# A change to a kernel

A Trainium2 kernel in raw Bass. Each change is traced through the code before it is run; then its result is given, and at the end why.

## The inputs

The reference program's inputs, by name, type and shape:

~~~text
x: float32 [128, 64, 128]
ctx_1024: float32 [128, 64, 128]
L0_xattn_Wq: float32 [128, 128]
L0_xattn_Wk: float32 [128, 128]
L0_xattn_Wv: float32 [128, 128]
L0_xattn_Wo: float32 [128, 128]
L0_ffn_W1: float32 [8, 128, 512]
L0_ffn_b1: float32 [8, 512]
L0_ffn_W2: float32 [8, 512, 128]
L0_ffn_b2: float32 [8, 128]
L0_ffn_Wr: float32 [128, 8]
L0_ffn_br: float32 [8]
L0_ffn_gamma: float32 [128]
L0_ffn_beta: float32 [128]
~~~

## The kernel

This version passes the check below. Parts that the changes do not touch are left out, as marked.

~~~python
from contextlib import ExitStack
import numpy as np
import concourse.bass as bass
from concourse import mybir
F32 = mybir.dt.float32
F32R = mybir.dt.float32r
BF16 = mybir.dt.bfloat16
I32 = mybir.dt.int32
ALU = mybir.AluOpType
ACT = mybir.ActivationFunctionType
AX = mybir.AxisListType
NB, S, D = 128, 64, 128
H, HD = 16, 8
E, F = 8, 512
FC = F // 128
SCALE = HD ** -0.5
EPS = 1e-5
MASKED = -1e30
NT = NB // 2
NP = NT // 2
GB = 8
HALF = GB // 2 * S
MAXBLK = (2 * NB + (GB - 1) * E) // GB
SLOTS = (MAXBLK + 1) * GB
NOBATCH = NB
def ge(eng, sem, n):
    if isinstance(n, int) and n <= 0:
        return
    eng.wait_ge(sem, n)
LOGIT, EXPW, PROB, TIE, CAND, PICK1, REST, PICK2, CWR, SEL, POS, SLOT = range(12)
def settle(eng, sem):
    eng.wait_ge(sem, 1)
def build(nc, x, ctxT, wq, wk, wv, wo, w1, b1, w2, b2, wr, br, gamma, beta, out):
    es = ExitStack()
    with es:
        def sb(name, shape, dt=F32):
            return es.enter_context(nc.sbuf_tensor(name, shape, dt))
        def sem(name):
            return es.enter_context(nc.semaphore(name))
        X = sb("x_res", [128, NT, D])
        ZT = sb("zT", [128, (NB + GB) * S])
        YT = sb("yT", [128, (NB + GB) * S])
# ... lines 43 to 45 left out
        B2A = sb("b2_all", [E, D])
        WR = sb("wr", [128, E])
        BR = sb("br", [128, E])
        GAM = sb("gamma_bc", [128, D])
        BET = sb("beta_bc", [128, D])
        WQ = sb("wq", [128, D])
        WK = sb("wk", [128, D])
        WV = sb("wv", [128, 2, D // 2])
        WO = sb("wo", [128, D])
        WOZ = sb("wo_half", [128, 2, D])
        ident = sb("ident", [128, 128])
# ... lines 57 to 60 left out
        jmask = sb("mask_j", [128, 4])
        r2mask = sb("mask_r2", [128, 2])
        minus_half = sb("minus_half", [128, 4])
        minus_one = sb("minus_one", [128, 4])
        eps = sb("eps", [128, 4])
        ones = sb("ones", [128, 128])
        before = sb("before", [128, 128])
        iota_e = sb("iota_e", [128, E])
        iota_s = sb("iota_slot", [128, SLOTS])
        iota_f = sb("iota_slot_of_block", [128, SLOTS])
        IOT = sb("iota_int", [128, SLOTS], I32)
        bcol = sb("batch_minus_filler", [128, 2])
        CT = sb("ctxT_pair", [128, 2, 256])
        XN = sb("xn", [128, 2, D])
        XK = sb("xnT_and_kT", [128, 512])
        QR = sb("q_by_row_group", [128, 2, 4, 4, S])
        KM = sb("k_by_head", [128, 2, 4, 4, S])
        VM = sb("v_blocks", [128, 2, 4, 8, 2, HD])
        SS = sb("scores_shifted", [128, 2, 512])
        PP = sb("probs", [128, 4, 512])
        PT = sb("probsT", [128, 2, 512])
        AT = sb("attnT", [128, 2, 2, 128])
        MX = sb("row_max", [128, 2, 8])
        SM = sb("row_sum", [128, 2, 8])
        RC = sb("row_sum_recip", [128, 2, 8])
# ... lines 86 to 93 left out
        ZZ = sb("z_pair", [128, 2, D])
        ZS = sb("z_sums", [128, NB])
        RL = sb("router", [128, 12, E])
        RV = sb("router_cols", [128, 16])
        CWT = sb("combine_T", [E, 128 + 8])
        NE1 = sb("expert_counts", [E, 4])
        NEI = sb("expert_counts_int", [E, 2], I32)
        NEB = sb("expert_blocks_bc", [E, 128])
        STI = sb("block_starts_int", [128, E + 1], I32)
        IDX = sb("slot_batch_int", [1, SLOTS], I32)
        OH = PP[:, 2:4, 0:SLOTS]
        OHF = PP[:, 1, 0:SLOTS]
        CW = sb("slot_weight", [128, SLOTS])
        XR = PP[:, 0:1, :].rearrange("p a (h t) -> p (a h) t", h=2)
        XGH = sb("gather_hi", [128, 2, HALF], F32R)
        XGL = sb("gather_lo", [128, 2, HALF], F32R)
# ... lines 110 to 114 left out
        G = QR[:, :, :, :, :].rearrange("p a b c d -> p (a b c d)").rearrange("p (h c t) -> p h c t", h=2, c=FC)
        GH = sb("gelu_hi", [128, 2, FC, HALF], F32R)
        GL = sb("gelu_lo", [128, 2, FC, HALF], F32R)
        ST3 = sb("ln3_stats", [128, 4, 4, 6])
        MV3 = sb("ln3_mv", [128, 4, 4, 2])
        RS3 = sb("ln3_rstd", [128, 4, 4])
        NB3 = sb("ln3_shift", [128, 4, 4])
        CWX = ZT[0:E, 0:2048].rearrange("p (k t) -> p k t", k=4)
        YN = KM[:, :, :, :, :].rearrange("p a b c d -> p (a b c d)").rearrange("p (k m d) -> p k m d", k=4, m=4)
        bank = [es.enter_context(nc.psum_tensor(f"bank{n}", [128, 512], F32)) for n in range(8)]
        S_ps, T_ps, A_ps, J0, J1 = bank[0:2], bank[2:4], bank[4:6], bank[6], bank[7]
# ... lines 126 to 129 left out
        g_const, g_chain, v_setup, v_chain = sem("g_const"), sem("g_chain"), sem("v_setup"), sem("v_chain")
# ... lines 131 to 141 left out
        g_eps2, g_rs2, v_sh2, a_z, p_zt, a_zt, v_zs, g_xb = (sem("g_eps2"), sem("g_rstd2"), sem("v_shift2"),
                                                             sem("a_z"), sem("p_zT"), sem("a_zT"), sem("v_zsum"),
                                                             sem("g_x_plus_beta"))
        p_r, v_r, a_r, v_rt, a_yt = sem("p_route"), sem("v_route"), sem("a_route"), sem("v_top_two"), sem("a_yT")
        d_xr = [sem("d_gather_half0"), sem("d_gather_half1")]
        a_hi, g_lo = sem("a_gather_hi"), sem("g_gather_lo")
        a_whi, g_w0, v_w, v_b1 = (sem("a_weights_hi"), sem("g_weights_0_split"), sem("v_weights_split"),
                                  sem("v_b1_expert"))
        v_wl = sem("v_weights_lo_part")
        p_begun = sem("p_expert_begun")
        p_h, a_g, a_gh, v_gh, v_gl, g_gl, p_o, v_c = (sem("p_hidden"), sem("a_gelu"), sem("a_gelu_hi"),
                                                      sem("v_gelu_hi"), sem("v_gelu_lo"), sem("g_gelu_lo"),
                                                      sem("p_ffn_out"), sem("v_combined"))
        p_y, v_bn3, v_mv3, g_eps3, g_rs3, g_nb3 = (sem("p_y"), sem("v_bn3"), sem("v_mv3"), sem("g_eps3"),
                                                   sem("g_rstd3"), sem("g_shift3"))
        g_nb3a = sem("g_shift3_part")
        a_cw = sem("a_token_weights")
        a_yn, g_gam, v_out = sem("a_y_normed"), sem("g_gamma"), sem("v_out")
        block = es.enter_context(nc.Block())
        def load_values(engine, cells, least, most, unchecked=None):
            return nc.values_load_multi_w_load_instructions(cells, engines=(engine,), min_val=least, max_val=most,
                                                            skip_runtime_bounds_check_because=unchecked)[1]
        def expert_bounds(engine, e2):
            return load_values(engine, STI[0:1, bass.ds(2 * e2, 3)], 0, MAXBLK)
        def half_batches(engine, g, half):
            return load_values(engine, IDX[0:1, bass.ds(8 * g + 4 * half, 4)], 0, NB + GB - 1,
                               "a batch or filler by the one-hots")
        def hidden_bank(half, c):
            return bank[c if half == 0 else (4, 5, 0, 1)[c]]
        @block.sync
        def _(sp):
            def load_expert(w1e, w2e, par):
                sp.dma_start(W1R[:, par, :], w1e).then_inc(d_ex[par], 16)
                sp.dma_start(W2R[:, par, :].rearrange("p (c d) -> p c d", d=D),
                             w2e.rearrange("(c p) d -> p c d", p=128)).then_inc(d_ex[par], 16)
            def gather(g):
                for half in range(2):
                    b = half_batches(mybir.EngineType.SP, g, half)
                    sp.wait_ge(g_lo, 2 * g + (half + 1))
                    for k in range(4):
                        sp.dma_start(XR[:, half, S * k:S * k + S],
                                     ZT[:, bass.ds(b[k] * S, S)]).then_inc(d_xr[half], 16)
            def gather_experts(e2, more):
                bounds = expert_bounds(mybir.EngineType.SP, e2)
                for par in range(2):
                    if not more and par == 0:
                        sp.wait_ge(v_w, E - 1)
                        load_expert(w1[0], w2[0], 0)
                    elif more:
                        settle(sp, v_setup)
                        sp.wait_ge(v_w, 2 * e2 + (par + 1))
                        load_expert(w1[bass.ds(2 * e2 + (par + 2), 1)].rearrange("o p f -> (o p) f"),
                                    w2[bass.ds(2 * e2 + (par + 2), 1)].rearrange("o f d -> (o f) d"), par)
                    with sp.Fori(bounds[par], bounds[par + 1]) as g:
                        gather(g)
                return bounds[2]
            xv = x.rearrange("(t p) d -> p t d", p=128)
            sp.dma_start(X[:, 0:4, :], xv[:, 0:4, :]).then_inc(d_x, 16)
# ... lines 200 to 210 left out
            with sp.Fori(1, NP // 2 - 1) as i:
                sp.wait_ge(d_x, 16 * i + 16)
                sp.dma_start(X[:, bass.ds(i * 4 + 4, 4), :], xv[:, bass.ds(i * 4 + 4, 4), :]).then_inc(d_x, 16)
                for par in range(2):
                    sp.wait_ge(p_v, 2 * i + (par - 1))
                    sp.dma_start(CT[:, par, :], ctxT[:, bass.ds(i * 512 + par * 256, 256)]).then_inc(d_ct[par], 16)
            for par in range(2):
                sp.wait_ge(p_v, NP - 3 + par)
                sp.dma_start(CT[:, par, :], ctxT[:, 256 * (NP - 2 + par):256 * (NP - 1 + par)]).then_inc(d_ct[par], 16)
            for e in range(2):
                load_expert(w1[e], w2[e], e)
            sp.wait_ge(v_r, 5)
            sp.wait_ge(g_w0, 2)
            sp.wait_ge(a_zt, NP)
            with sp.Fori(0, E // 2 - 1) as e2:
                gather_experts(e2, True)
# ... lines 227 to 230 left out
            with sp.Fori(0, 4) as o:
                for k in range(4):
                    sp.wait_ge(v_out, o * 4 + (k + 1))
                    sp.dma_start(ov[:, bass.ds(o * 16 + 4 * k, 4), :], YN[:, k, :, :]).then_inc(d_out[k], 16)
            for k in range(4):
                sp.wait_ge(d_out[k], 80)
        @block.tensor
        def _(pe):
            def prep_xk(P, par):
                ge(pe, a_xn, P + 1)
                ge(pe, a_q, P)
                for k in range(2):
                    nc.tensor.transpose(J0[:, 128 * k:128 * k + 128], XN[:, k, :], ident[:, :])
                nc.tensor.matmul(J0[:, 256:512], WK[:, :], CT[:, par, :], start=True, stop=True).then_inc(p_xk, 1)
            def prep_q(P):
                ge(pe, a_xk, P + 1)
                nc.tensor.matmul(J0[:, 0:256], WQ[:, :], XK[:, 0:256], start=True, stop=True).then_inc(p_q, 1)
            def prep_v(P, par, x2_before):
                ge(pe, v_x2, x2_before)
                ge(pe, a_v, P)
                for b in range(4):
                    for j2 in range(2):
                        mm = nc.tensor.matmul(J1[64 * j2:64 * j2 + 64, 64 * b:64 * b + 64],
                                              CT[:, par, 64 * b:64 * b + 64], WV[:, j2, :], start=True, stop=True)
                mm.then_inc(p_v, 1)
# ... lines 256 to 269 left out
            def turn(i, k):
                U = 8 * i + k
                ge(pe, g_norm, U + 1)
                ge(pe, a_pt, U - 1)
                for b in range(4):
                    mm = nc.tensor.transpose(T_ps[k % 2][:, 128 * b:128 * b + 128],
                                             PP[:, k % 4, 128 * b:128 * b + 128], ident[:, :])
                mm.then_inc(p_t, 1)
            def attend(i, k):
                U, P, T, s, par = 8 * i + k, 2 * i + k // 4, 4 * i + k // 2, k % 4, k // 4 % 2
                if s == 0:
                    ge(pe, a_v, P + 1)
                if s % 2 == 0:
                    ge(pe, a_at, T - 1)
                ge(pe, a_pt, U + 1)
                for b in range(4):
                    mm = nc.tensor.matmul(A_ps[k // 2 % 2][32 * b:32 * b + 32, 128 * (k % 2):128 * (k % 2) + 128],
                                          VM[:, par, s, 2 * b:2 * b + 2, :, :].rearrange("p a b c -> p (a b c)"),
                                          PT[:, k % 2, 128 * b:128 * b + 128], start=True, stop=True)
                mm.then_inc(p_pv, 1)
            def project(T, t, z_before, v_before):
                ge(pe, a_at, T + 1)
                ge(pe, v_x2, T)
                ge(pe, a_zt, z_before)
                ge(pe, a_v, v_before)
                for b in range(2):
                    for r2 in range(2):
                        mm = nc.tensor.matmul(J1[64 * b:64 * b + 64, 0:D], AT[:, t, b, 64 * r2:64 * r2 + 64],
                                              WOZ[:, r2, :], start=(r2 == 0), stop=(r2 == 1))
                mm.then_inc(p_w, 1)
            def turn_z(P, x2_before):
                ge(pe, a_z, P + 1)
                ge(pe, v_x2, x2_before)
                if isinstance(P, int):
                    ge(pe, a_zt, P)
                for k in range(2):
                    mm = nc.tensor.transpose(J1[:, 128 * k:128 * k + 128], ZZ[:, k, :], ident[:, :])
                mm.then_inc(p_zt, 1)
# ... lines 308 to 347 left out
            pe.wait_ge(a_q, NP)
            nc.tensor.matmul(J0[:, 0:E], ZS[:, :], WR[:, :], start=True, stop=True).then_inc(p_r, 1)
            pe.wait_ge(v_r, 2)
            pe.wait_ge(a_zt, NP)
            nc.tensor.transpose(J1[0:E, 0:128], RL[:, CWR, :], ident[:, :])
            nc.tensor.matmul(A_ps[0][:, 0:E], before[:, :], RL[:, SEL, :], start=True, stop=True)
            nc.tensor.matmul(A_ps[1][0:E, 0:1], RL[:, SEL, :], ones[:, 0:1], start=True, stop=True).then_inc(p_r, 1)
            pe.wait_ge(v_r, 3)
            nc.tensor.matmul(J0[:, 0:E + 1], NEB[:, :], before[0:E, 0:E + 1], start=True, stop=True).then_inc(p_r, 1)
            pe.wait_ge(v_r, 4)
            nc.tensor.matmul(J0[0:1, 0:SLOTS], bcol[:, 0:1], OH[:, 0, :], start=True, stop=False)
            nc.tensor.matmul(J0[0:1, 0:SLOTS], bcol[:, 1:2], OHF, start=False, stop=True)
            nc.tensor.matmul(J1[:, 0:SLOTS], ones[:, :], OH[:, 1, :], start=True, stop=True).then_inc(p_r, 1)
            pe.nop().then_inc(p_h, 8)
            pe.nop().then_inc(p_o, 2)
            pe.wait_ge(v_r, 5)
            pe.wait_ge(g_w0, 2)
            with pe.Fori(0, E // 2) as e2:
                bounds = expert_bounds(mybir.EngineType.PE, e2)
                for par in range(2):
                    pe.wait_ge(v_w, 2 * e2 + (par + 1))
                    pe.nop().then_inc(p_begun, 1)
                    with pe.Fori(bounds[par], bounds[par + 1]) as g:
# ... lines 371 to 380 left out
                        for half in range(2):
                            pe.wait_ge(v_c, 8 * g + (4 * half + 4))
                            ps = bank[6 + half][:, 0:HALF]
                            for c in range(FC):
                                pe.wait_ge(v_gl if c % 2 == 0 else g_gl, 4 * g + (2 * half + c // 2 + 5))
                                cols = slice(128 * c, 128 * c + 128)
                                nc.tensor.matmul(ps, W2H[:, par, cols], GH[:, half, c, :], start=(c == 0), stop=False)
                                nc.tensor.matmul(ps, W2H[:, par, cols], GL[:, half, c, :], start=False, stop=False)
                                mm = nc.tensor.matmul(ps, W2L[:, par, cols], GH[:, half, c, :],
                                                      start=False, stop=(c == FC - 1))
                            mm.then_inc(p_o, 1)
            blocks = pe.value_load(STI[0:1, E:E + 1], min_val=1, max_val=MAXBLK)
            pe.wait_ge(v_c, 8 * blocks + 8)
            for t in range(NT):
                ge(pe, a_yn, t - 7)
                ps, k = bank[t % 8][:, 0:D], t // 4 % 4
                ge(pe, a_cw, t // 4 + 1)
                nc.tensor.matmul(ps, CWX[:, k, 128 * (t % 4):128 * (t % 4) + 128], B2A[:, :], start=True, stop=False)
                nc.tensor.matmul(ps, YT[:, 128 * t:128 * t + 128], ident[:, :],
                                 start=False, stop=True).then_inc(p_y, 1)
        @block.scalar
        def _(act):
            def prep_v(P, par):
                act.wait_ge(p_v, P + 1)
                ge(act, p_pv, 4 * P - 4)
                for j2 in range(2):
                    rows = slice(64 * j2, 64 * j2 + 64)
                    ins = nc.scalar.activation(VM[rows, par, :, :, j2, :].rearrange("p b g d -> p (b g) d"),
                                               J1[rows, 0:256].rearrange("p (n d) -> p n d", d=HD), ACT.Copy)
                    ins.then_inc(a_vh if j2 == 0 else a_v, 1)
            def prep_xk(P):
                act.wait_ge(p_xk, P + 1)
                ge(act, g_km, P)
                ge(act, p_q, P)
                nc.scalar.activation(XK[:, :], J0[:, :], ACT.Copy).then_inc(a_xk, 1)
            def prep_q(P, par):
                act.wait_ge(p_q, P + 1)
                ge(act, p_s, 4 * P - 4)
                for r in range(4):
                    rows = slice(32 * r, 32 * r + 32)
                    nc.scalar.activation(QR[rows, par, :, r, :], J0[rows, 0:256].rearrange("p (b q) -> p b q", q=S),
                                         ACT.Copy).then_inc(a_q if r == 3 else a_qp, 1)
            def norm1(P):
                act.wait_ge(v_sh1, P + 1)
                ge(act, p_xk, P)
                for k in range(2):
                    nc.scalar.activation(XN[:, k, :], X[:, bass.ds(2 * P + k, 1), :].rearrange("p o d -> p (o d)"),
                                         ACT.Identity, bias=SH1[:, k:k + 1],
                                         scale=RS1[:, k:k + 1]).then_inc(a_xnp if k == 0 else a_xn, 1)
            def norm2(P):
                act.wait_ge(v_sh2, P + 1)
                ge(act, p_zt, P)
                for k in range(2):
                    nc.scalar.activation(ZZ[:, k, :], X[:, bass.ds(2 * P + k, 1), :].rearrange("p o d -> p (o d)"),
                                         ACT.Identity, bias=SH2[:, k:k + 1],
                                         scale=RS2[:, k:k + 1]).then_inc(a_zp if k == 0 else a_z, 1)
            def keep_z(P):
                act.wait_ge(p_zt, P + 1)
                nc.scalar.activation(ZT[:, bass.ds(P * 256, 256)], J1[:, 0:256], ACT.Copy).then_inc(a_zt, 1)
# ... lines 440 to 486 left out
            def split_hi(loads, par):
                act.wait_ge(d_ex[par], 32 * loads)
                nc.scalar.activation(W1H[:, par, :], W1R[:, par, :], ACT.Copy).then_inc(a_whi, 1)
                nc.scalar.activation(W2H[:, par, :], W2R[:, par, :], ACT.Copy).then_inc(a_whi, 1)
            split_hi(1, 0)
            act.wait_ge(g_const, 3)
            act.wait_ge(a_zt, NP)
            nc.scalar.activation(YT[:, :], ZT[:, :], ACT.Copy).then_inc(a_yt, 1)
            act.wait_ge(v_r, 1)
            nc.scalar.activation(RL[:, EXPW, :], RL[:, LOGIT, :], ACT.Exp, bias=RV[:, 1:2]).then_inc(a_r, 1)
            act.wait_ge(v_rt, 1)
            nc.scalar.activation(RV[:, 9:10], RV[:, 8:9], ACT.Exp).then_inc(a_r, 1)
            act.nop().then_inc(a_g, 8)
            act.wait_ge(v_r, 5)
            def gather_hi(g, half):
                act.wait_ge(d_xr[half], 64 * g + 64)
                act.wait_ge(p_h, 8 * g + (4 * half + 4))
                nc.scalar.activation(XGH[:, half, :], XR[:, half, :], ACT.Copy).then_inc(a_hi, 1)
            nc.scalar.activation(RV[:, 15:16], RV[:, 9:10], ACT.Gelu)
            for half in range(2):
                gather_hi(0, half)
            with act.Fori(0, E // 2) as e2:
                bounds = expert_bounds(mybir.EngineType.Activation, e2)
                for par in range(2):
                    settle(act, v_setup)
                    act.wait_ge(p_o, 2 * bounds[par] + 2)
                    split_hi(e2 + (par + 1), 1 - par)
                    act.wait_ge(v_b1, 2 * e2 + (par + 1))
# ... lines 515 to 526 left out
            def token_weights(n, k):
                nc.scalar.activation(CWX[:, k, :].rearrange("p (b q) -> p b q", q=S),
                                     CWT[:, bass.ds(8 * n, 8)].unsqueeze(2).to_broadcast([E, 8, S]),
                                     ACT.Copy).then_inc(a_cw, 1)
            blocks = load_values(mybir.EngineType.Activation, STI[0:1, E:E + 1], 1, MAXBLK)[0]
            act.wait_ge(v_c, 8 * blocks + 8)
            act.wait_ge(g_lo, 2 * blocks + 4)
            token_weights(0, 0)
            with act.Fori(0, 4) as o:
                for k in range(4):
                    token_weights(4 * o + (k + 1), (k + 1) % 4)
                    act.wait_ge(g_nb3, 4 * o + (k + 1))
                    act.wait_ge(d_out[k], 16 * o + 16)
                    for m in range(4):
                        nc.scalar.activation(YN[:, k, m, :], bank[(4 * k + m) % 8][:, 0:D], ACT.Identity,
                                             bias=NB3[:, k, m:m + 1], scale=RS3[:, k, m:m + 1]).then_inc(a_yn, 1)
        @block.vector
        def _(dve):
            chain = [0]
            def link(ins):
                chain[0] += 1
                ins.then_inc(v_chain, 1)
                dve.wait_ge(v_chain, chain[0])
# ... lines 550 to 562 left out
            def shift1(P):
                dve.wait_ge(g_rs1, P + 1)
                nc.vector.scalar_tensor_tensor(SH1[:, :], MV1[:, :, 0], -1.0, RS1[:, :],
                                               ALU.mult, ALU.mult).then_inc(v_sh1, 1)
            def shift2(P, h):
                dve.wait_ge(g_rs2, P + 1)
                nc.vector.scalar_tensor_tensor(SH2[:, :], MV2[:, 2 * h:2 * h + 2, 0], -1.0, RS2[:, :],
                                               ALU.mult, ALU.mult).then_inc(v_sh2, 1)
            def residual(T):
                xt = X[:, bass.ds(T, 1), :].rearrange("p o d -> p (o d)")
                dve.wait_ge(p_w, T + 1)
                nc.vector.tensor_tensor(xt, J1[:, 0:D], xt, ALU.add).then_inc(v_x2, 1)
            def stats2(T, k):
                xt = X[:, bass.ds(T, 1), :].rearrange("p o d -> p (o d)")
                settle(dve, v_setup)
                dve.wait_ge(v_x2, T + 1)
                nc.vector.bn_stats(ST2[:, k, :], xt).then_inc(v_bn2, 1)
            def mean2(T, slot, k):
                settle(dve, v_setup)
                dve.wait_ge(v_bn2, T + 1)
                nc.vector.bn_aggr(MV2[:, slot, :], ST2[:, k, :]).then_inc(v_mv2, 1)
            def zsum(P):
                dve.wait_ge(a_zt, P + 1)
                nc.vector.reduce_sum(ZS[:, bass.ds(4 * P, 4)],
                                     ZT[:, bass.ds(256 * P, 256)].rearrange("p (b q) -> p b q", q=S),
                                     AX.X).then_inc(v_zs, 1)
# ... lines 589 to 651 left out
            def pick(w, onehot, top, least):
                link(nc.vector.reduce_max(RV[:, top:top + 1], RL[:, w, :], AX.X))
                link(nc.vector.tensor_scalar(RL[:, TIE, :], RL[:, w, :], RV[:, top:top + 1], None, ALU.is_equal))
                link(nc.vector.scalar_tensor_tensor(RL[:, CAND, :], RL[:, TIE, :], -float(E), iota_e[:, :],
                                                    ALU.mult, ALU.add))
                link(nc.vector.tensor_reduce(RV[:, least:least + 1], RL[:, CAND, :], AX.X, ALU.min))
                link(nc.vector.tensor_scalar(RL[:, onehot, :], RL[:, CAND, :], RV[:, least:least + 1], None,
                                             ALU.is_equal))
# ... lines 660 to 687 left out
            nc.vector.tensor_scalar(NEB[:, :], ones[0:E, :], NE1[:, 0:1], None, ALU.mult).then_inc(v_r, 1)
            dve.wait_ge(p_r, 3)
            link(nc.vector.tensor_copy(STI[:, :], J0[:, 0:E + 1]))
            link(nc.vector.scalar_tensor_tensor(RL[:, SLOT, :], J0[:, 0:E], float(GB), RL[:, POS, :],
# ... lines 692 to 695 left out
                link(nc.vector.tensor_scalar(OH[:, n, :], iota_s[:, :], RV[:, 13 + n:14 + n], None, ALU.is_equal))
            link(nc.vector.tensor_scalar(CW[:, :], OH[:, 0, :], RV[:, 11:12], None, ALU.mult))
            link(nc.vector.tensor_tensor(OH[:, 0, :], OH[:, 0, :], OH[:, 1, :], ALU.add))
            link(nc.vector.tensor_tensor(OHF, OH[:, 0, :], iota_f[:, :], ALU.mult))
            nc.vector.scalar_tensor_tensor(OH[:, 1, :], OH[:, 1, :], RV[:, 12:13], CW[:, :],
                                           ALU.mult, ALU.add).then_inc(v_r, 1)
            dve.wait_ge(v_r, 4)
            dve.wait_ge(p_r, 4)
            link(nc.vector.scalar_tensor_tensor(IDX[:, :], J0[0:1, 0:SLOTS], float(NOBATCH), iota_f[0:1, :],
                                                ALU.add, ALU.add))
            nc.vector.tensor_copy(CW[:, :], J1[:, 0:SLOTS]).then_inc(v_r, 1)
            dve.nop().then_inc(v_gl, 4)
            dve.nop().then_inc(v_c, 8)
            dve.nop().then_inc(v_w, 1)
            nc.vector.tensor_copy(B1E[:, 0, :], B1A[:, 0, :]).then_inc(v_b1, 1)
            dve.wait_ge(a_yt, 1)
            with dve.Fori(0, E // 2) as e2:
                bounds = expert_bounds(mybir.EngineType.DVE, e2)
                for par in range(2):
                    other = 1 - par
# ... lines 716 to 723 left out
                    with dve.Fori(bounds[par], bounds[par + 1]) as g:
# ... lines 725 to 732 left out
                        for half in range(2):
# ... lines 734 to 736 left out
                            for k in range(4):
                                yt = YT[:, bass.ds(b[k] * S, S)]
                                nc.vector.scalar_tensor_tensor(
                                    yt, bank[6 + half][:, S * k:S * k + S], CW[:, bass.ds(8 * g + (4 * half + k), 1)],
                                    yt, ALU.mult, ALU.add).then_inc(v_c, 1)
            def stats3(o, k):
                for m in range(4):
                    settle(dve, v_setup)
                    dve.wait_ge(p_y, 16 * o + (4 * k + m + 1))
                    nc.vector.bn_stats(ST3[:, k, m, :], bank[(4 * k + m) % 8][:, 0:D]).then_inc(v_bn3, 1)
                for m in range(4):
                    settle(dve, v_setup)
                    dve.wait_ge(v_bn3, 16 * o + (4 * k + m + 1))
                    nc.vector.bn_aggr(MV3[:, k, m, :], ST3[:, k, m, :]).then_inc(v_mv3, 1)
            def finish(o, k, T):
                dve.wait_ge(g_gam, 4 * o + (k + 1))
                nc.vector.tensor_tensor(YN[:, k, :, :], YN[:, k, :, :], X[:, bass.ds(T, 4), :],
                                        ALU.add).then_inc(v_out, 1)
            dve.wait_ge(g_xb, NP)
            stats3(0, 0)
            for k in range(1, 4):
                stats3(0, k)
                finish(0, k - 1, 4 * k - 4)
            with dve.Fori(1, 4) as o:
                for k in range(4):
                    stats3(o, k)
                    if k == 0:
                        dve.wait_ge(g_gam, 4 * o)
                        nc.vector.tensor_tensor(YN[:, 3, :, :], YN[:, 3, :, :], X[:, bass.ds(16 * o - 4, 4), :],
                                                ALU.add).then_inc(v_out, 1)
                    else:
                        finish(o, k - 1, 16 * o + (4 * k - 4))
            finish(3, 3, 60)
        @block.gpsimd
        def _(pool):
            chain = [0]
            def link(ins):
                chain[0] += 1
                ins.then_inc(g_chain, 1)
                pool.wait_ge(g_chain, chain[0])
            def keep(t, op, base, pattern, mult, fill=0.0):
                link(nc.gpsimd.affine_select(out=t, in_=t, compare_op=op, fill=fill, base=base, pattern=pattern,
                                             channel_multiplier=mult))
            for t, v in ((ident[:, :], 0.0), (cmask[:, :, :], 0.0), (grp8[:, :], 1.0), (grp16[:, :], 1.0),
                         (minus_half[:, :], -0.5), (minus_one[:, :], -1.0), (eps[:, :], EPS)):
                link(nc.gpsimd.memset(t, v))
            keep(ident[:, :], ALU.not_equal, 0, [[-1, 128]], 1, 1.0)
            link(nc.gpsimd.tensor_copy(identb[:, :], ident[:, :]))
# ... lines 785 to 791 left out
            def rstd(mv, rs, eps_sem, rs_sem, n):
                nc.gpsimd.tensor_tensor(rs, mv, eps[:, 0:rs.shape[-1]], ALU.add).then_inc(eps_sem, 1)
                pool.wait_ge(eps_sem, n)
                nc.gpsimd.tensor_tensor(rs, rs, minus_half[:, 0:rs.shape[-1]], ALU.pow).then_inc(rs_sem, 1)
            def rstd1(P):
                pool.wait_ge(v_mv1, 2 * P + 2)
                ge(pool, a_xn, P)
                rstd(MV1[:, :, 1], RS1[:, :], g_eps1, g_rs1, P + 1)
            def rstd2(P, h):
                pool.wait_ge(v_mv2, 2 * P + 2)
                ge(pool, a_z, P)
                rstd(MV2[:, 2 * h:2 * h + 2, 1], RS2[:, :], g_eps2, g_rs2, P + 1)
            def spread_k(P, par, batches):
                pool.wait_ge(a_xk, P + 1)
                ge(pool, p_s, 4 * P - 4)
                for b in batches:
                    ins = nc.gpsimd.tensor_tensor(KM[:, par, b, :, :],
                                                  XK[:, 256 + S * b:256 + S * b + S].unsqueeze(1)
                                                  .to_broadcast([128, 4, S]),
                                                  jmask[:, :].unsqueeze(2).to_broadcast([128, 4, S]), ALU.mult)
                    ins.then_inc(g_km if b == 3 else g_kmb, 1)
            def x_plus_beta(P, tile):
                pool.wait_ge(a_z, P + 1)
                xp = X[:, bass.ds(tile, 2), :]
                nc.gpsimd.tensor_tensor(xp, xp, BET[:, :].unsqueeze(1).to_broadcast([128, 2, D]),
                                        ALU.add).then_inc(g_xb, 1)
# ... lines 818 to 864 left out
            pool.wait_ge(a_whi, 2)
            nc.gpsimd.tensor_tensor(W1L[:, 0, :], W1R[:, 0, :], W1H[:, 0, :], ALU.subtract).then_inc(g_w0, 1)
            nc.gpsimd.tensor_tensor(W2L[:, 0, :], W2R[:, 0, :], W2H[:, 0, :], ALU.subtract).then_inc(g_w0, 1)
            pool.nop().then_inc(g_lo, 2)
            pool.nop().then_inc(g_gl, 4)
            def gather_lo(g, half):
                pool.wait_ge(a_hi, 2 * g + (half + 1))
                nc.gpsimd.tensor_tensor(XGL[:, half, :], XR[:, half, :], XGH[:, half, :],
                                        ALU.subtract).then_inc(g_lo, 1)
            for half in range(2):
                gather_lo(0, half)
            pool.wait_ge(v_r, 5)
            blocks = pool.value_load(STI[0:1, E:E + 1], min_val=1, max_val=MAXBLK)
            with pool.Fori(0, blocks) as g:
                for half in range(2):
                    pool.wait_ge(p_o, 2 * g + (half + 1))
                    for c in range(1, FC, 2):
                        pool.wait_ge(a_g, 8 * g + (4 * half + c + 9))
                        nc.gpsimd.tensor_tensor(GL[:, half, c, :], G[:, half, c, :], GH[:, half, c, :],
                                                ALU.subtract).then_inc(g_gl, 1)
                    gather_lo(g + 1, half)
            with pool.Fori(0, 4) as o:
                for k in range(4):
                    pool.wait_ge(v_mv3, 16 * o + (4 * k + 4))
                    rstd(MV3[:, k, :, 1], RS3[:, k, :], g_eps3, g_rs3, 4 * o + (k + 1))
                    pool.wait_ge(g_rs3, 4 * o + (k + 1))
                    nc.gpsimd.tensor_tensor(NB3[:, k, :], MV3[:, k, :, 0], RS3[:, k, :], ALU.mult).then_inc(g_nb3a, 1)
                    pool.wait_ge(g_nb3a, 4 * o + (k + 1))
                    nc.gpsimd.tensor_tensor(NB3[:, k, :], NB3[:, k, :], minus_one[:, :], ALU.mult).then_inc(g_nb3, 1)
                    pool.wait_ge(a_yn, 16 * o + (4 * k + 4))
                    nc.gpsimd.tensor_tensor(YN[:, k, :, :], YN[:, k, :, :],
                                            GAM[:, :].unsqueeze(1).to_broadcast([128, 4, D]),
                                            ALU.mult).then_inc(g_gam, 1)
def kernel(**inputs):
    import concourse.bacc as bacc
    from concourse.bass_utils import run_bass_kernel_spmd
    a = {k: np.asarray(v) for k, v in inputs.items()}
    wvT = a["L0_xattn_Wv"].T.reshape(D, 4, 2, 2, HD)
    wv = wvT.transpose(0, 3, 1, 2, 4)
    wv = wv.reshape(D, 2, 2, 2, 2, HD).transpose(0, 1, 2, 4, 3, 5)
    woT = a["L0_xattn_Wo"].T.reshape(2, 2, 2, 2, HD, D)
    arrays = {
        "x": a["x"].reshape(NB * S, D),
        "ctxT": a["ctx_1024"].reshape(NB * S, D).T,
        "wq": a["L0_xattn_Wq"].T,
        "wk": a["L0_xattn_Wk"].T,
        "wv": wv.reshape(D, 2, D // 2),
        "wo": woT.transpose(0, 2, 1, 3, 4, 5).reshape(D, D),
        "w1": a["L0_ffn_W1"],
        "b1": a["L0_ffn_b1"].reshape(E, FC, 128).transpose(2, 0, 1),
        "w2": a["L0_ffn_W2"],
        "b2": a["L0_ffn_b2"],
        "wr": a["L0_ffn_Wr"],
        "br": a["L0_ffn_br"],
        "gamma": a["L0_ffn_gamma"],
        "beta": a["L0_ffn_beta"],
    }
    arrays = {k: np.ascontiguousarray(v) for k, v in arrays.items()}
    nc = bacc.Bacc("TRN2", target_bir_lowering=False, num_devices=1)
    args = {k: nc.dram_tensor("in_" + k, v.shape, F32, kind="ExternalInput").ap() for k, v in arrays.items()}
    out = nc.dram_tensor("out", (NB * S, D), F32, kind="ExternalOutput").ap()
    build(nc, **args, out=out)
    r = run_bass_kernel_spmd(nc, [{"in_" + k: v for k, v in arrays.items()}], core_ids=[0])
    return r.results[0]["out"].reshape(NB, S, D)
~~~

## The check

Each version is built for the chip and then run in the instruction-level simulator with its race detector on. The run must end, and the outputs must be finite and agree with the reference within bounds. A version can fail by a data race, a semaphore race, a deadlock, NaN or inf, wrong values, a read of memory that it has not written, or a refusal by the build. The simulator fills memory that was never written with NaN and refuses most reads of bytes that still belong to an earlier tile.

## Change 1, to the kernel above

~~~diff
--- before.py
+++ after.py
@@ -61,7 +61,6 @@
         jmask = sb("mask_j", [128, 4])
         r2mask = sb("mask_r2", [128, 2])
         minus_half = sb("minus_half", [128, 4])
-        minus_one = sb("minus_one", [128, 4])
         eps = sb("eps", [128, 4])
         ones = sb("ones", [128, 128])
         before = sb("before", [128, 128])
@@ -144,6 +143,7 @@
                                                              sem("g_x_plus_beta"))
         p_r, v_r, a_r, v_rt, a_yt = sem("p_route"), sem("v_route"), sem("a_route"), sem("v_top_two"), sem("a_yT")
         d_xr = [sem("d_gather_half0"), sem("d_gather_half1")]
+        g_xr = sem("g_gather_last")
         a_hi, g_lo = sem("a_gather_hi"), sem("g_gather_lo")
         a_whi, g_w0, v_w, v_b1 = (sem("a_weights_hi"), sem("g_weights_0_split"), sem("v_weights_split"),
                                   sem("v_b1_expert"))
@@ -152,9 +152,9 @@
         p_h, a_g, a_gh, v_gh, v_gl, g_gl, p_o, v_c = (sem("p_hidden"), sem("a_gelu"), sem("a_gelu_hi"),
                                                       sem("v_gelu_hi"), sem("v_gelu_lo"), sem("g_gelu_lo"),
                                                       sem("p_ffn_out"), sem("v_combined"))
-        p_y, v_bn3, v_mv3, g_eps3, g_rs3, g_nb3 = (sem("p_y"), sem("v_bn3"), sem("v_mv3"), sem("g_eps3"),
-                                                   sem("g_rstd3"), sem("g_shift3"))
-        g_nb3a = sem("g_shift3_part")
+        p_y, v_bn3, v_mv3, g_eps3, g_rs3, v_nb3 = (sem("p_y"), sem("v_bn3"), sem("v_mv3"), sem("g_eps3"),
+                                                   sem("g_rstd3"), sem("v_shift3"))
+        v_bn3p, v_mv3p, a_ynp = sem("v_bn3_part"), sem("v_mv3_part"), sem("a_y_normed_part")
         a_cw = sem("a_token_weights")
         a_yn, g_gam, v_out = sem("a_y_normed"), sem("g_gamma"), sem("v_out")
         block = es.enter_context(nc.Block())
@@ -178,12 +178,14 @@
                 for half in range(2):
                     b = half_batches(mybir.EngineType.SP, g, half)
                     sp.wait_ge(g_lo, 2 * g + (half + 1))
-                    for k in range(4):
+                    for k in range(3):
                         sp.dma_start(XR[:, half, S * k:S * k + S],
                                      ZT[:, bass.ds(b[k] * S, S)]).then_inc(d_xr[half], 16)
             def gather_experts(e2, more):
                 bounds = expert_bounds(mybir.EngineType.SP, e2)
                 for par in range(2):
+                    with sp.Fori(bounds[par], bounds[par + 1]) as g:
+                        gather(g)
                     if not more and par == 0:
                         sp.wait_ge(v_w, E - 1)
                         load_expert(w1[0], w2[0], 0)
@@ -192,8 +194,6 @@
                         sp.wait_ge(v_w, 2 * e2 + (par + 1))
                         load_expert(w1[bass.ds(2 * e2 + (par + 2), 1)].rearrange("o p f -> (o p) f"),
                                     w2[bass.ds(2 * e2 + (par + 2), 1)].rearrange("o f d -> (o f) d"), par)
-                    with sp.Fori(bounds[par], bounds[par + 1]) as g:
-                        gather(g)
                 return bounds[2]
             xv = x.rearrange("(t p) d -> p t d", p=128)
             sp.dma_start(X[:, 0:4, :], xv[:, 0:4, :]).then_inc(d_x, 16)
@@ -219,7 +219,7 @@
                 sp.dma_start(CT[:, par, :], ctxT[:, 256 * (NP - 2 + par):256 * (NP - 1 + par)]).then_inc(d_ct[par], 16)
             for e in range(2):
                 load_expert(w1[e], w2[e], e)
-            sp.wait_ge(v_r, 5)
+            sp.wait_ge(v_r, 6)
             sp.wait_ge(g_w0, 2)
             sp.wait_ge(a_zt, NP)
             with sp.Fori(0, E // 2 - 1) as e2:
@@ -356,11 +356,12 @@
             nc.tensor.matmul(J0[:, 0:E + 1], NEB[:, :], before[0:E, 0:E + 1], start=True, stop=True).then_inc(p_r, 1)
             pe.wait_ge(v_r, 4)
             nc.tensor.matmul(J0[0:1, 0:SLOTS], bcol[:, 0:1], OH[:, 0, :], start=True, stop=False)
-            nc.tensor.matmul(J0[0:1, 0:SLOTS], bcol[:, 1:2], OHF, start=False, stop=True)
+            nc.tensor.matmul(J0[0:1, 0:SLOTS], bcol[:, 1:2], OHF, start=False, stop=True).then_inc(p_r, 1)
+            pe.wait_ge(v_r, 5)
             nc.tensor.matmul(J1[:, 0:SLOTS], ones[:, :], OH[:, 1, :], start=True, stop=True).then_inc(p_r, 1)
             pe.nop().then_inc(p_h, 8)
             pe.nop().then_inc(p_o, 2)
-            pe.wait_ge(v_r, 5)
+            pe.wait_ge(v_r, 7)
             pe.wait_ge(g_w0, 2)
             with pe.Fori(0, E // 2) as e2:
                 bounds = expert_bounds(mybir.EngineType.PE, e2)
@@ -391,13 +392,15 @@
                             mm.then_inc(p_o, 1)
             blocks = pe.value_load(STI[0:1, E:E + 1], min_val=1, max_val=MAXBLK)
             pe.wait_ge(v_c, 8 * blocks + 8)
-            for t in range(NT):
-                ge(pe, a_yn, t - 7)
-                ps, k = bank[t % 8][:, 0:D], t // 4 % 4
-                ge(pe, a_cw, t // 4 + 1)
-                nc.tensor.matmul(ps, CWX[:, k, 128 * (t % 4):128 * (t % 4) + 128], B2A[:, :], start=True, stop=False)
-                nc.tensor.matmul(ps, YT[:, 128 * t:128 * t + 128], ident[:, :],
-                                 start=False, stop=True).then_inc(p_y, 1)
+            for n in range(NT // 4):
+                k = n % 4
+                ge(pe, a_yn, n - 3)
+                ge(pe, a_cw, n + 1)
+                for m in range(4):
+                    t, ps = 4 * n + m, bank[k][:, 128 * m:128 * m + 128]
+                    nc.tensor.matmul(ps, CWX[:, k, 128 * m:128 * m + 128], B2A[:, :], start=True, stop=False)
+                    mm = nc.tensor.matmul(ps, YT[:, 128 * t:128 * t + 128], ident[:, :], start=False, stop=True)
+                mm.then_inc(p_y, 1)
         @block.scalar
         def _(act):
             def prep_v(P, par):
@@ -488,21 +491,22 @@
                 act.wait_ge(d_ex[par], 32 * loads)
                 nc.scalar.activation(W1H[:, par, :], W1R[:, par, :], ACT.Copy).then_inc(a_whi, 1)
                 nc.scalar.activation(W2H[:, par, :], W2R[:, par, :], ACT.Copy).then_inc(a_whi, 1)
+            act.wait_ge(v_r, 1)
+            nc.scalar.activation(RL[:, EXPW, :], RL[:, LOGIT, :], ACT.Exp, bias=RV[:, 1:2]).then_inc(a_r, 1)
+            act.wait_ge(v_rt, 1)
+            nc.scalar.activation(RV[:, 9:10], RV[:, 8:9], ACT.Exp).then_inc(a_r, 1)
             split_hi(1, 0)
             act.wait_ge(g_const, 3)
             act.wait_ge(a_zt, NP)
             nc.scalar.activation(YT[:, :], ZT[:, :], ACT.Copy).then_inc(a_yt, 1)
-            act.wait_ge(v_r, 1)
-            nc.scalar.activation(RL[:, EXPW, :], RL[:, LOGIT, :], ACT.Exp, bias=RV[:, 1:2]).then_inc(a_r, 1)
-            act.wait_ge(v_rt, 1)
-            nc.scalar.activation(RV[:, 9:10], RV[:, 8:9], ACT.Exp).then_inc(a_r, 1)
+            nc.scalar.activation(RV[:, 15:16], RV[:, 8:9], ACT.Gelu)
             act.nop().then_inc(a_g, 8)
-            act.wait_ge(v_r, 5)
+            act.wait_ge(v_r, 6)
             def gather_hi(g, half):
-                act.wait_ge(d_xr[half], 64 * g + 64)
+                act.wait_ge(d_xr[half], 48 * g + 48)
+                act.wait_ge(g_xr, 2 * g + (half + 1))
                 act.wait_ge(p_h, 8 * g + (4 * half + 4))
                 nc.scalar.activation(XGH[:, half, :], XR[:, half, :], ACT.Copy).then_inc(a_hi, 1)
-            nc.scalar.activation(RV[:, 15:16], RV[:, 9:10], ACT.Gelu)
             for half in range(2):
                 gather_hi(0, half)
             with act.Fori(0, E // 2) as e2:
@@ -535,11 +539,12 @@
             with act.Fori(0, 4) as o:
                 for k in range(4):
                     token_weights(4 * o + (k + 1), (k + 1) % 4)
-                    act.wait_ge(g_nb3, 4 * o + (k + 1))
+                    act.wait_ge(v_nb3, 4 * o + (k + 1))
                     act.wait_ge(d_out[k], 16 * o + 16)
                     for m in range(4):
-                        nc.scalar.activation(YN[:, k, m, :], bank[(4 * k + m) % 8][:, 0:D], ACT.Identity,
-                                             bias=NB3[:, k, m:m + 1], scale=RS3[:, k, m:m + 1]).then_inc(a_yn, 1)
+                        nc.scalar.activation(YN[:, k, m, :], bank[k][:, 128 * m:128 * m + 128], ACT.Identity,
+                                             bias=NB3[:, k, m:m + 1],
+                                             scale=RS3[:, k, m:m + 1]).then_inc(a_yn if m == 3 else a_ynp, 1)
         @block.vector
         def _(dve):
             chain = [0]
@@ -696,19 +701,21 @@
                 link(nc.vector.tensor_scalar(OH[:, n, :], iota_s[:, :], RV[:, 13 + n:14 + n], None, ALU.is_equal))
             link(nc.vector.tensor_scalar(CW[:, :], OH[:, 0, :], RV[:, 11:12], None, ALU.mult))
             link(nc.vector.tensor_tensor(OH[:, 0, :], OH[:, 0, :], OH[:, 1, :], ALU.add))
-            link(nc.vector.tensor_tensor(OHF, OH[:, 0, :], iota_f[:, :], ALU.mult))
+            nc.vector.tensor_tensor(OHF, OH[:, 0, :], iota_f[:, :], ALU.mult).then_inc(v_r, 1)
             nc.vector.scalar_tensor_tensor(OH[:, 1, :], OH[:, 1, :], RV[:, 12:13], CW[:, :],
                                            ALU.mult, ALU.add).then_inc(v_r, 1)
-            dve.wait_ge(v_r, 4)
             dve.wait_ge(p_r, 4)
-            link(nc.vector.scalar_tensor_tensor(IDX[:, :], J0[0:1, 0:SLOTS], float(NOBATCH), iota_f[0:1, :],
-                                                ALU.add, ALU.add))
+            nc.vector.scalar_tensor_tensor(IDX[:, :], J0[0:1, 0:SLOTS], float(NOBATCH), iota_f[0:1, :],
+                                           ALU.add, ALU.add).then_inc(v_r, 1)
+            dve.wait_ge(v_r, 6)
+            dve.wait_ge(p_r, 5)
             nc.vector.tensor_copy(CW[:, :], J1[:, 0:SLOTS]).then_inc(v_r, 1)
             dve.nop().then_inc(v_gl, 4)
             dve.nop().then_inc(v_c, 8)
             dve.nop().then_inc(v_w, 1)
             nc.vector.tensor_copy(B1E[:, 0, :], B1A[:, 0, :]).then_inc(v_b1, 1)
             dve.wait_ge(a_yt, 1)
+            dve.wait_ge(v_r, 7)
             with dve.Fori(0, E // 2) as e2:
                 bounds = expert_bounds(mybir.EngineType.DVE, e2)
                 for par in range(2):
@@ -739,34 +746,41 @@
                                 nc.vector.scalar_tensor_tensor(
                                     yt, bank[6 + half][:, S * k:S * k + S], CW[:, bass.ds(8 * g + (4 * half + k), 1)],
                                     yt, ALU.mult, ALU.add).then_inc(v_c, 1)
-            def stats3(o, k):
+            def stats3(o, c):
+                k = c % 4
+                dve.wait_ge(p_y, 4 * o + (c + 1))
                 for m in range(4):
-                    settle(dve, v_setup)
-                    dve.wait_ge(p_y, 16 * o + (4 * k + m + 1))
-                    nc.vector.bn_stats(ST3[:, k, m, :], bank[(4 * k + m) % 8][:, 0:D]).then_inc(v_bn3, 1)
+                    nc.vector.bn_stats(ST3[:, k, m, :],
+                                       bank[k][:, 128 * m:128 * m + 128]).then_inc(v_bn3 if m == 3 else v_bn3p, 1)
+                settle(dve, v_setup)
+                dve.wait_ge(v_bn3, 4 * o + (c + 1))
                 for m in range(4):
-                    settle(dve, v_setup)
-                    dve.wait_ge(v_bn3, 16 * o + (4 * k + m + 1))
-                    nc.vector.bn_aggr(MV3[:, k, m, :], ST3[:, k, m, :]).then_inc(v_mv3, 1)
-            def finish(o, k, T):
-                dve.wait_ge(g_gam, 4 * o + (k + 1))
-                nc.vector.tensor_tensor(YN[:, k, :, :], YN[:, k, :, :], X[:, bass.ds(T, 4), :],
+                    nc.vector.bn_aggr(MV3[:, k, m, :], ST3[:, k, m, :]).then_inc(v_mv3 if m == 3 else v_mv3p, 1)
+            def shift3(o, c):
+                k = c % 4
+                dve.wait_ge(g_rs3, 4 * o + (c + 1))
+                nc.vector.scalar_tensor_tensor(NB3[:, k, :], MV3[:, k, :, 0], -1.0, RS3[:, k, :],
+                                               ALU.mult, ALU.mult).then_inc(v_nb3, 1)
+            def finish(o, c):
+                k = c % 4
+                dve.wait_ge(g_gam, 4 * o + (c + 1))
+                nc.vector.tensor_tensor(YN[:, k, :, :], YN[:, k, :, :], X[:, bass.ds(16 * o + 4 * c, 4), :],
                                         ALU.add).then_inc(v_out, 1)
             dve.wait_ge(g_xb, NP)
-            stats3(0, 0)
-            for k in range(1, 4):
-                stats3(0, k)
-                finish(0, k - 1, 4 * k - 4)
+            for c in range(4):
+                stats3(0, c)
+                if c >= 1:
+                    shift3(0, c - 1)
+                if c >= 2:
+                    finish(0, c - 2)
             with dve.Fori(1, 4) as o:
-                for k in range(4):
-                    stats3(o, k)
-                    if k == 0:
-                        dve.wait_ge(g_gam, 4 * o)
-                        nc.vector.tensor_tensor(YN[:, 3, :, :], YN[:, 3, :, :], X[:, bass.ds(16 * o - 4, 4), :],
-                                                ALU.add).then_inc(v_out, 1)
-                    else:
-                        finish(o, k - 1, 16 * o + (4 * k - 4))
-            finish(3, 3, 60)
+                for c in range(4):
+                    stats3(o, c)
+                    shift3(o, c - 1)
+                    finish(o, c - 2)
+            shift3(3, 3)
+            finish(3, 2)
+            finish(3, 3)
         @block.gpsimd
         def _(pool):
             chain = [0]
@@ -778,7 +792,7 @@
                 link(nc.gpsimd.affine_select(out=t, in_=t, compare_op=op, fill=fill, base=base, pattern=pattern,
                                              channel_multiplier=mult))
             for t, v in ((ident[:, :], 0.0), (cmask[:, :, :], 0.0), (grp8[:, :], 1.0), (grp16[:, :], 1.0),
-                         (minus_half[:, :], -0.5), (minus_one[:, :], -1.0), (eps[:, :], EPS)):
+                         (minus_half[:, :], -0.5), (eps[:, :], EPS)):
                 link(nc.gpsimd.memset(t, v))
             keep(ident[:, :], ALU.not_equal, 0, [[-1, 128]], 1, 1.0)
             link(nc.gpsimd.tensor_copy(identb[:, :], ident[:, :]))
@@ -871,9 +885,15 @@
                 pool.wait_ge(a_hi, 2 * g + (half + 1))
                 nc.gpsimd.tensor_tensor(XGL[:, half, :], XR[:, half, :], XGH[:, half, :],
                                         ALU.subtract).then_inc(g_lo, 1)
+            def gather_last(g, half):
+                b = pool.value_load(IDX[0:1, bass.ds(8 * g + (4 * half + 3), 1)], min_val=0, max_val=NB + GB - 1)
+                nc.gpsimd.tensor_copy(XR[:, half, 3 * S:4 * S], ZT[:, bass.ds(b * S, S)]).then_inc(g_xr, 1)
+            pool.wait_ge(v_r, 6)
+            pool.wait_ge(a_zt, NP)
+            for half in range(2):
+                gather_last(0, half)
             for half in range(2):
                 gather_lo(0, half)
-            pool.wait_ge(v_r, 5)
             blocks = pool.value_load(STI[0:1, E:E + 1], min_val=1, max_val=MAXBLK)
             with pool.Fori(0, blocks) as g:
                 for half in range(2):
@@ -882,19 +902,26 @@
                         pool.wait_ge(a_g, 8 * g + (4 * half + c + 9))
                         nc.gpsimd.tensor_tensor(GL[:, half, c, :], G[:, half, c, :], GH[:, half, c, :],
                                                 ALU.subtract).then_inc(g_gl, 1)
+                        if c == 1:
+                            gather_last(g + 1, half)
                     gather_lo(g + 1, half)
-            with pool.Fori(0, 4) as o:
-                for k in range(4):
-                    pool.wait_ge(v_mv3, 16 * o + (4 * k + 4))
-                    rstd(MV3[:, k, :, 1], RS3[:, k, :], g_eps3, g_rs3, 4 * o + (k + 1))
-                    pool.wait_ge(g_rs3, 4 * o + (k + 1))
-                    nc.gpsimd.tensor_tensor(NB3[:, k, :], MV3[:, k, :, 0], RS3[:, k, :], ALU.mult).then_inc(g_nb3a, 1)
-                    pool.wait_ge(g_nb3a, 4 * o + (k + 1))
-                    nc.gpsimd.tensor_tensor(NB3[:, k, :], NB3[:, k, :], minus_one[:, :], ALU.mult).then_inc(g_nb3, 1)
-                    pool.wait_ge(a_yn, 16 * o + (4 * k + 4))
-                    nc.gpsimd.tensor_tensor(YN[:, k, :, :], YN[:, k, :, :],
-                                            GAM[:, :].unsqueeze(1).to_broadcast([128, 4, D]),
-                                            ALU.mult).then_inc(g_gam, 1)
+            def rstd3(o, c):
+                pool.wait_ge(v_mv3, 4 * o + (c + 1))
+                rstd(MV3[:, c % 4, :, 1], RS3[:, c % 4, :], g_eps3, g_rs3, 4 * o + (c + 1))
+            def scale3(o, c):
+                yn = YN[:, c % 4, :, :]
+                pool.wait_ge(a_yn, 4 * o + (c + 1))
+                nc.gpsimd.tensor_tensor(yn, yn, GAM[:, :].unsqueeze(1).to_broadcast([128, 4, D]),
+                                        ALU.mult).then_inc(g_gam, 1)
+            for c in range(4):
+                rstd3(0, c)
+                if c >= 1:
+                    scale3(0, c - 1)
+            with pool.Fori(1, 4) as o:
+                for c in range(4):
+                    rstd3(o, c)
+                    scale3(o, c - 1)
+            scale3(3, 3)
 def kernel(**inputs):
     import concourse.bacc as bacc
     from concourse.bass_utils import run_bass_kernel_spmd
~~~

### Trace

1. The hunks in order.
 - `minus_one` is dropped; `g_xr`, `v_nb3`, `v_bn3p`, `v_mv3p` and `a_ynp` are added; `g_nb3` and `g_nb3a` go.
 - SP gathers three of four batches by DMA, runs an expert's gathers before its `load_expert`, and waits `v_r` 6.
 - PE splits the last routing step (`p_r` 4 and 5), waits `v_r` 7, and packs four token tiles into one bank (`bank[k]`, k = n % 4).
 - ACT moves both Exps and the warm-up Gelu earlier; `d_xr` counts by 48 and `g_xr` is waited.
 - DVE recounts `v_r`, takes over the shift of norm 3, and pipelines chunks.
 - Pool gains `gather_last`, `rstd3` and `scale3`.

2. Counting `v_r`. `NEB` still gives 3. The new order is OHF 4, `OH[:, 1]` 5, IDX 6, CW 7. PE at 4 reads `OH[:, 0]` (finished under its `link`) and OHF. At 5 it reads `OH[:, 1]`. OHF lost its `link`, but the next DVE instruction reads `OH[:, 1]`, RV and CW, never OHF. `p_r` 4 comes from the J0 pair and 5 from the J1 matmul; DVE waits 4 before reading J0 and 5 before reading J1. Could PE reuse J0 or J1 too early? It waits `v_r` 7, after both reads. The counts agree.

3. CW is read as a scalar in the DVE loop by the engine that wrote it. `dve.wait_ge(v_r, 7)` stands before the loop, so the read follows completion. SP, ACT and Pool wait 6: IDX is complete then, and STI was linked before. None of their printed uses touches CW.

4. ACT's move. Exp needs `v_r` 1 and `v_rt`, now ahead of `split_hi(1, 0)`. Does routing wait on ACT work that now comes later? Of the printed PE waits there, `a_q` and `a_zt` are on ACT work from before this point and `v_r` is raised by DVE; the printed DVE waits are on `p_r` and `v_r`, and `a_yt` is waited only before the expert loop. Pool's `a_whi` wait feeds `g_w0`, needed only after routing. Some DVE routing lines are left out. The Gelu reads `RV[:, 8:9]`, ready after `v_rt`, and writes column 15, which no printed routing line uses. No cycle appears.

5. `gather_last` operands. g reaches blocks ≤ 39, so the largest index is 8·39+7 = 319, inside SLOTS = 320. A batch is at most 135, and ZT has 136·64 columns. The copy is SBUF to SBUF on Pool, which is legal. It writes columns 192:256 of XR while the DMAs write 0:192: disjoint bytes, all inside `PP[:, 0]`, while OHF and OH occupy rows 1 to 3. Old attention users of PP slot 0 are behind `pool.wait_ge(a_zt, NP)`.

6. Ordering of XR. `gather_hi(0, 0)` waits `d_xr[0]` ≥ 48 and `g_xr` ≥ 1; half 1 waits `g_xr` ≥ 2. For g = 5 the waits are 288 and 11 or 12. Each half receives 3·16 per block, and SP's `g_lo` wait keeps the next three DMAs back until `gather_lo` of the previous block, itself after ACT's copy, is complete. `gather_lo` reads Pool's own bytes after `a_hi`, hence after `g_xr`. Consecutive Pool instructions are no barrier between cores, as the Trainium skill's GPSIMD page states; here the copy stays within partitions. Overwrite: `gather_last(g + 1, half)` comes after `gather_lo(g, half)`, which waited for ACT's read of the same half; Pool's own read there is covered through the `a_g` wait before the copy.

7. Does the new ACT-on-Pool wait form a cycle? At g, Pool waits `p_o` 2g+half+1 (output of block g−1) and `a_g` for c = 1, then copies. `gather_hi(g + 1, half)` already needs all four hidden chunks of block g. Its place among ACT's gelus is left out (lines 515 to 526); a cycle would need it before gelu c = 1 of the same half. No printed line shows that.

8. End of the gathers: `CWX` overwrites ZT after `g_lo` ≥ 2·blocks+4, which is the nop's 2 plus 2(blocks+1). The last `gather_lo` implies the last `gather_last`, so no reader of ZT remains.

9. SP reordering. Expert 0's gathers now precede the load of expert 2. Gather g needs only `gather_lo(g − 1)`, one block ahead of compute. ACT wants expert 2 at the start of expert 1; its load follows expert 0's last gather and waits `v_w` ≥ 1, the nop. Expert 3's load follows expert 1's gathers with `v_w` ≥ 2, produced while expert 0 runs. At the end, expert 6's gathers, then `v_w` ≥ 7, then the dummy load, which ACT wants for expert 7 as load 5 of parity 0. This closes without a cycle.

10. Packed bank. Four groups in one bank each begin with `start=True`, clearing the bank's bits. The PSUM page of the Trainium skill says bits, not data, are cleared, and that only an open group would suffer. Each group is two consecutive matmuls, so the earlier one is closed. Columns 128m to 128m+127 fit 512. n = 4 waits `a_yn` ≥ 1: ACT has read bank 0, and DVE's stats precede that through `v_nb3`. DVE and ACT work on a bank only after `p_y` or `v_nb3`, so no collision. n = 15 waits 12, chunk 11, the earlier user of bank 3.

11. `CWX` reuse: `token_weights(4, 0)` runs after ACT waited `v_nb3` 3; chunk 0's matmuls were complete for `v_nb3` 1. `token_weights(16, 0)` reads CWT columns 128:136, inside 136.

12. DVE pipeline. The prologue gives shifts 0 to 2 and finishes 0 and 1. At o = 1: c = 0 does shift 3 and finish 2 (`finish(1, -2)`: k = 2, wait `g_gam` 3, tile 8); c = 1 finishes chunk 3 at tile 12. At o = 3, c = 3 finishes chunk 13; the tail shifts 15 and finishes 14 and 15 at tiles 56 and 60. All 16 chunks occur once, in order, as SP's `v_out` counts expect.

13. Progress. Step n needs `p_y` n+1, so `a_cw` n+1, issued by ACT after chunk n−2, whose shift was at DVE step n−1. Pool's `rstd3(n)` precedes `scale3(n − 1)`; the latter needs ACT chunk n−1, needing shift n−1, needing only `rstd3(n − 1)`. Finish n−2 needs `scale3(n − 2)`, already reachable. No wait points forward.

14. Reuse of RS3 and NB3 at chunk n: Pool passed `a_yn` n−1 in `scale3(n − 2)`, beyond n−3. DVE passed `g_gam` n−1 before shift n. MV3's Pool reads precede `g_rs3`, waited in shift n−4. Aggregation waits `v_bn3` from the fourth stats; the first three finish earlier because VectorE is strict FIFO with a pipeline flush per instruction. The multiplier −1.0 keeps the old shift value, so deleting `minus_one` leaves no printed reader.

15. Weighing. No fault follows from the printed lines. The riskiest new access is Pool's write to `XR[:, half, 192:256]`; it closes by `act.wait_ge(g_xr, 2 * g + (half + 1))` on the read side and, on the overwrite, by `pool.wait_ge(a_hi, 2 * g + (half + 1))` for ACT's read and the `a_g` wait for Pool's own. Residual doubt sits in left-out ACT and DVE lines. The forecast is a pass.

Verdict before the run: it passes the check (chance of passing: 80 in 100).

### Result

The version passed the check.

## Why change 1 passed

A near version failed with a data race:

~~~text
RaceCondition: Single-core race (core 0)
READ(router_cols) without proper synchronization with prior op WRITE(router_cols) which is Activation instruction #706, but this READ is only synchronized with Activation instructions through #705.
Prior Instruction I-2688 : ACT Activation wait:S[v_top_two]>=1 out=[dt.float32@router_cols_set+9:[[16, 128], [1, 1]]] in=[dt.float32@router_cols_set+8:[[16, 128], [1, 1]], 0, 1, 0] func=ActivationFunctionType.Exp  update:S[a_route]++1
Current Instruction I-2695 : ACT Activation out=[dt.float32@router_cols_set+15:[[16, 128], [1, 1]]] in=[dt.float32@router_cols_set+9:[[16, 128], [1, 1]], 0, 1, 0] func=ActivationFunctionType.Gelu 
~~~

From that version to this one (the hunks that bear on the fault; 7 others are left out):

~~~diff
--- before.py
+++ after.py
@@ -499,5 +500,5 @@
             act.wait_ge(a_zt, NP)
             nc.scalar.activation(YT[:, :], ZT[:, :], ACT.Copy).then_inc(a_yt, 1)
-            nc.scalar.activation(RV[:, 15:16], RV[:, 9:10], ACT.Gelu)
+            nc.scalar.activation(RV[:, 15:16], RV[:, 8:9], ACT.Gelu)
             act.nop().then_inc(a_g, 8)
             act.wait_ge(v_r, 6)
~~~

The place most easily broken is the warm-up `nc.scalar.activation(RV[:, 15:16], RV[:, 8:9], ACT.Gelu)`, now ahead of `act.wait_ge(v_r, 6)`. Its operand `RV[:, 8:9]` is the one the second Exp reads, behind `act.wait_ge(v_rt, 1)` on the same engine, so the Gelu reads nothing that the Scalar engine itself has written unwaited.

The near version read `RV[:, 9:10]` there. The message pairs I-2688, the Exp that writes `router_cols_set+9`, with I-2695, the Gelu that reads it, "only synchronized with Activation instructions through #705" while the Exp is #706. The two versions differ at that line in the operand alone. The rule, as the message shows it for the Scalar engine, is that, TensorE's matmuls and transposes apart, program order between two compute instructions of one engine does not order a read after a write; a wait or an explicit drain must carry the completion.

In the kernel before change 1 the Gelu also read column 9, but stood after `act.wait_ge(v_r, 5)`. The routing on DVE that leads to that count likely waits `a_r`; those lines are not printed.

The norm 3 pipeline of change 1 holds by its counts: four closed groups per bank, `ge(pe, a_yn, n - 3)` before reuse, and `g_rs3`, `v_nb3`, `a_yn`, `g_gam` in turn for each chunk.

The trace in hindsight. The forecast was right. Step 4 decided it: the Gelu "reads `RV[:, 8:9]`, ready after `v_rt`". It did not ask why column 9 would have failed: the Exp on the same engine writes it, with no wait between that covers its completion.

Step 13 is false where it says shift n−1 is "needing only `rstd3(n − 1)`". `g_rs3` is its only own wait, but on DVE it also follows `stats3` of chunk n and so `p_y` n+1. That needs `a_cw` n+1, issued after ACT's chunk n−2, so there is still no cycle.

Step 7 rested on the left-out ACT loop and step 4 partly on left-out DVE routing lines. The pass settles, in the simulator, the doubt about a cycle through `g_xr` and the packed-bank reuse. It does not settle the chip.

To carry over. When an instruction moves ahead of a semaphore wait, check each operand for an earlier write by the same engine, since that wait may have been the only thing ordering them. Here the moved Gelu was safe only because its input became a column that `v_rt` already covered.
